# Linear attention followed by a top-two mixture-of-experts feed-forward block

A Trainium2 kernel in raw Bass, and a series of changes to it. Each change is traced through the code, then its result is given.

Phase A runs a software pipeline over batches: `steps(a, n)` projects the 128-token tiles of batch `a` while it finishes attention, output product, second norm and routing of batch `n`. Pool then scatters the routing records into `table`, and phase B gathers rows per expert, runs the two expert products as hi/lo float32r pairs and adds the weighted rows to `out`. All engines are ordered by counting semaphores; some counts have a head start, such as `w1_ready`, which must stand at `RING` = 4 for the four loads ahead of the batch loop. During the last batch, where `a` is `None`, the first expert's `w1` is split out of the four slots of `stage1` by ScalarE (hi) and VectorE (lo), and the first four parts of its `w2` are loaded into `stage2`. The loads printed for that batch make `NT` and `PAIRS` both 8.

## The inputs

The reference program's inputs, by name, type and shape:

~~~text
L0_attn_hidden_states: float32 [4, 1024, 512]
L0_attn_q_w: float32 [512, 512]
L0_attn_q_b: float32 [512]
L0_attn_k_w: float32 [512, 512]
L0_attn_k_b: float32 [512]
L0_attn_v_w: float32 [512, 512]
L0_attn_v_b: float32 [512]
L0_attn_o_w: float32 [512, 512]
L0_attn_o_b: float32 [512]
L0_ffn_gating_w: float32 [512, 8]
L0_ffn_w1: float32 [8, 512, 2048]
L0_ffn_b1: float32 [8, 2048]
L0_ffn_w2: float32 [8, 2048, 512]
L0_ffn_b2: float32 [8, 512]
~~~

## The kernel

This version passes the check below. Parts that the changes do not touch are left out, as marked.

~~~python
from contextlib import ExitStack
import concourse.bass as bass
from concourse import mybir
F32 = mybir.dt.float32
F32R = mybir.dt.float32r
I32 = mybir.dt.int32
ALU = mybir.AluOpType
ACT = mybir.ActivationFunctionType
AX = mybir.AxisListType
P = 128
HEAD_DIM = 32
LN_EPS = 1e-5
Z_EPS = 1e-6
W_EPS = 1e-8
CAPACITY_NUM, CAPACITY_DEN = 5, 4
TOP_K = 2
PAD = 256
def moe_block(nc, x_in, wq_t, bq, wk_t, bk, wv_t, bv, wo_t, bo, gate_w, w1, b1, w2, b2, out):
    B, S, D = x_in.shape
    E, _, HID = w1.shape
    T = B * S
    NT = S // P
    KC = D // P
    G = KC
    HPG = P // HEAD_DIM
    CAP = T * TOP_K * CAPACITY_NUM // (E * CAPACITY_DEN)
    SLOTS = E * CAP
    TT = 256
    HT = TT // P
    TPE = CAP // TT
    MC = HID // P
    PAIRS = MC // 2
    HB = S // 512
    R = NT * E
    ROUTE_STEPS = 38 + NT
    RING = 4
# ... lines 37 to 39 left out
    normed = nc.dram_tensor("normed", [T + PAD, D], F32).ap()
    normed_t = normed[0:T, :].rearrange("(b t p) d -> b t p d", b=B, p=P)
    table = nc.dram_tensor("slot_table", [SLOTS, 2], F32).ap()
    table_t = table.rearrange("(g h p) c -> g p h c", h=HT, p=P)
    ctx = ExitStack()
    with ctx:
        def sb(name, shape, dt=F32, scope=ctx):
            return scope.enter_context(nc.sbuf_tensor(name, shape, dt))
        def sem(name):
            return ctx.enter_context(nc.semaphore(name))
        bank = [ctx.enter_context(nc.psum_tensor(f"bank{i}", [P, 512], F32)) for i in range(8)]
# ... lines 51 to 54 left out
        EXTRA, BEFORE = range(2)
# ... lines 56 to 132 left out
        kvd_done = n_("kvd_done")
        q_full, qt_done, qm_done, qe_done, qp_done = n_("q_full"), n_("qt_done"), n_("qm_done"), n_("qe_done"), n_("qp_done")
        num_full, z_read, z_rec, at_done = n_("num_full"), n_("z_read"), n_("z_rec"), n_("at_done")
        o_full, x1_done = n_("o_full"), n_("x1_done")
        x1_stored = [n_(f"x1_stored{i}") for i in range(2)]
        stats2_done, mv2_done, ve2_done, rstd2_done, x1n_done = n_("stats2_done"), n_("mv2_done"), n_("ve2_done"), n_("rstd2_done"), n_("x1n_done")
        x1n_stored = [n_(f"x1n_stored{i}") for i in range(2)]
        nt_full, nt_done = n_("nt_full"), n_("nt_done")
        lg_full = n_("lg_full")
        route = n_("route")
        lg_exp_in, lg_exp = n_("lg_exp_in"), n_("lg_exp")
        cnt_done, cum_full = n_("cnt_done"), n_("cum_full")
        rec_done = n_("rec_done")
        ids_done = n_("ids_done")
        scattered = [n_(f"scattered{i}") for i in range(4)]
        recs_free = n_("recs_free")
        phase_a = n_("phase_a")
        pb = ExitStack()
        LEAD = 4
        STEPS = LEAD + NT + 6
        W1_STEPS = [j if j < RING else j + 1 for j in range(PAIRS)]
        Z0 = 3 * R
        QC = HB * KC
        N_ATT = B * QC
        def due(batch_, i, count=NT):
            return batch_ is not None and 0 <= i < count
        carrier = n_("carrier")
        planned, plan_ready = n_("planned"), n_("plan_ready")
        def carry(eng):
            eng.sem_inc(carrier, 1)
        def tiles_of(eng, e):
            e_ = slice(e, e + 1) if isinstance(e, int) else bass.ds(e, 1)
            return (eng.value_load(plan[0:1, EXTRA, e_], min_val=0, max_val=TPE - 1),
                    eng.value_load(plan[0:1, BEFORE, e_], min_val=0, max_val=E * TPE))
        def staged(eng, n):
            eng.wait_ge(st_landed[n % 2], 16 * (n // 2 + 1))
        def alloc_b():
            names = {}
            b = lambda name, shape, dt=F32: names.__setitem__(name, sb(name, shape, dt, pb))
            b("w1_hi", [P, KC, HID], F32R)
            b("w1_lo", [P, KC, HID], F32R)
            b("stage2", [P, RING, 1024])
            b("w2_hi", [P, MC, D], F32R)
            b("w2_lo", [P, MC, D], F32R)
# ... lines 177 to 195 left out
        ys, b1_all, b1_cur, b2_cur, tab_g, tab_s = (nb[k] for k in ("ys", "b1_all", "b1_cur", "b2_cur", "tab_g", "tab_s"))
        w1_landed = [n_(f"w1_landed{i}") for i in range(RING)]
        w2_landed = [n_(f"w2_landed{i}") for i in range(RING)]
        w1_split_hi, w1_ready = n_("w1_split_hi"), n_("w1_ready")
        w2_split_hi, w2_ready = n_("w2_split_hi"), n_("w2_ready")
# ... lines 201 to 214 left out
        LAG = 2
        block = ctx.enter_context(nc.Block())
        @block.sync
        def _(sp):
            def load_x(b, i):
                sp.dma_start(xb[:, i, :], xrows[b, i] if isinstance(b, int) else
                             xrows[bass.ds(b, 1), i].rearrange("a p d -> (a p) d")).then_inc(x_landed[i], 16)
            for i in range(2):
# ... lines 223 to 245 left out
            sp.dma_start(table.rearrange("(p s) c -> p s c", p=P), tabinit[:]).then_inc(tab_stored, 16)
            def load_w1(e, j):
                sp.wait_ge(w1_ready, PAIRS * e + j + 1)
                w1v = w1[e] if isinstance(e, int) else w1[bass.ds(e, 1)].rearrange("a d h -> (a d) h")
                sp.dma_start(stage1[:, j % RING, :].rearrange("p (c h) -> p c h", c=KC),
                             w1v[:, 256 * j:256 * (j + 1)].rearrange("(c p) h -> p c h", p=P)) \
                    .then_inc(w1_landed[j % RING], 16)
            def load_w2(e, j):
                sp.wait_ge(w2_ready, PAIRS * e + j + 1)
                w2v = w2[e] if isinstance(e, int) else w2[bass.ds(e, 1)].rearrange("a h d -> (a h) d")
                sp.dma_start(stage2[:, j % RING, :].rearrange("p (c d) -> p c d", c=2),
                             w2v[256 * j:256 * (j + 1), :].rearrange("(c p) d -> p c d", p=P)) \
                    .then_inc(w2_landed[j % RING], 16)
            def batch(b, last):
                for i in range(NT):
                    v = NT * b + i
                    sp.wait_ge(x1_done, v + 1)
                    sp.dma_start(out_t[bass.ds(b, 1), i].rearrange("a p d -> (a p) d"), x1[:, i % 2, :]) \
                        .then_inc(x1_stored[i % 2], 16)
                    if last and i < RING:
                        load_w1(0, RING + i)
                    elif last:
                        if i == RING:
                            sp.wait_ge(q_full, N_ATT)
                        load_w2(0, i - RING)
                    else:
                        sp.dma_start(xb[:, i, :], xrows[bass.ds(b + 1, 1), i].rearrange("a p d -> (a p) d")) \
                            .then_inc(x_landed[i], 16)
                    sp.wait_ge(x1n_done, v + 1)
                    sp.dma_start(normed_t[bass.ds(b, 1), i].rearrange("a p d -> (a p) d"), x1n[:, i % 2, :]) \
                        .then_inc(x1n_stored[i % 2], 16)
            sp.wait_ge(st_lo, 4)
            for j in range(RING):
                load_w1(0, j)
            with sp.Fori(0, B - 1) as b:
                batch(b, False)
            batch(B - 1, True)
            for i in range(2):
                sp.wait_ge(x1_stored[i], 16 * (T // P // 2 + 1))
                sp.wait_ge(x1n_stored[i], 16 * (T // P // 2 + 1))
            def load_tab_g(g):
                sp.dma_start(tab_g[:], table_t[bass.ds(g, 1)].rearrange("a p h c -> (a p) h c")
                             if not isinstance(g, int) else table_t[g]).then_inc(tabg_landed, 16)
            def load_tab_s(g):
                sp.dma_start(tab_s[:], table_t[bass.ds(g, 1)].rearrange("a p h c -> (a p) h c")
                             if not isinstance(g, int) else table_t[g]).then_inc(tabs_landed, 16)
            sp.wait_ge(phase_a, 4)
            load_tab_g(0)
            with nc.allow_non_contiguous_dma(reason="biases laid out by partition"):
                sp.dma_start(b1_all[:], b1.rearrange("e (c p) -> p e c", p=P)).then_inc(b1_landed, 16)
            for j in range(RING, PAIRS):
                load_w2(0, j)
            def tile_loads(g, n, following):
                sp.wait_ge(adds_done, g + 1)
                load_tab_s(n)
                if following is not None:
                    for h in range(HT):
                        sp.wait_ge(gathered[h], 16 * (g + 1))
                    load_tab_g(following)
            def load_b2(e, before):
                sp.wait_ge(y_read, HT * before + 1)
                b2v = b2[e:e + 1, :] if isinstance(e, int) else b2[bass.ds(e, 1), :]
                sp.dma_start(b2_cur[:], b2v.rearrange("a d -> (a d)").partition_broadcast(P)).then_inc(b2_landed, 16)
            def expert(e, more):
                extra, before = tiles_of(sp, e)
                load_b2(e, before)
                if more:
                    for j in range(RING):
                        load_w1(e + 1, j)
                        load_w2(e + 1, j)
                with sp.Fori(0, TPE - 1) as t:
                    with sp.If(t < extra):
                        tile_loads(before + t, e * TPE + t, e * TPE + t + 1)
                tile_loads(before + extra, e * TPE + extra, (e + 1) * TPE if more else None)
                if more:
                    for j in range(RING, PAIRS + 2):
                        if j < PAIRS:
                            load_w1(e + 1, j)
                        if j >= RING + 2:
                            load_w2(e + 1, j - 2)
            with sp.Fori(0, E - 1) as e:
                expert(e, True)
            expert(E - 1, False)
        @block.gpsimd
        def _(pool):
# ... lines 331 to 340 left out
            nc.gpsimd.affine_select(out=headmask[:], in_=headmask[:], compare_op=ALU.is_ge, fill=0.0, base=0,
                                    pattern=[[-HEAD_DIM, HPG], [0, HEAD_DIM]], channel_multiplier=1).then_inc(mask_cut, 1)
            nc.gpsimd.affine_select(out=upper[:], in_=upper[:], compare_op=ALU.is_ge, fill=0.0, base=-1,
                                    pattern=[[1, P]], channel_multiplier=-1).then_inc(const_done, 1)
            pool.wait_ge(mask_cut, 1)
            nc.gpsimd.affine_select(out=headmask[:], in_=headmask[:], compare_op=ALU.is_ge, fill=0.0,
                                    base=HEAD_DIM - 1, pattern=[[HEAD_DIM, HPG], [0, HEAD_DIM]],
                                    channel_multiplier=-1).then_inc(const_done, 1)
            pool.wait_ge(small_landed, 80)
            def norm_scale(v, done, var, tmp_, out_, step_done, ready):
                pool.wait_ge(done, v + 1)
                carry(pool)
                nc.gpsimd.tensor_scalar(tmp_, var, LN_EPS, None, ALU.add).then_inc(step_done, 1)
                pool.wait_ge(step_done, v + 1)
                nc.gpsimd.tensor_tensor(out_, tmp_, nhalf[:], ALU.pow).then_inc(ready, 1)
            def steps(a, n, first=0):
                for s in range(first, STEPS):
                    i = s - LEAD
                    if due(a, i):
                        norm_scale(NT * a + i, mv_done, mv[:, i % 2, 1:2], ve[:, i % 2:i % 2 + 1],
                                   rstd[:, i % 2:i % 2 + 1], ve_done, rstd_done)
                    i = s - LEAD - 1
                    if due(a, i):
                        pool.wait_ge(xn_done, NT * a + i + 1)
                        nc.gpsimd.tensor_tensor(xb[:, i, :], xb[:, i, :], bob[:], ALU.add).then_inc(bo_added, 1)
                    i = s - 2
                    if due(n, i):
                        norm_scale(NT * n + i, mv2_done, mv2[:, 1:2], ve2[:], rstd2[:], ve2_done, rstd2_done)
                if n is not None:
                    scatter(n)
            def scatter(b):
                pool.wait_ge(rec_done, b + 2)
                carry(pool)
                for i in range(NT):
                    for c in range(TOP_K):
                        nc.gpsimd.indirect_dma_start(
                            out=table, out_offset=bass.IndirectOffsetOnAxis(ap=slot_i[:, c, i:i + 1], axis=0),
                            in_=rec[:, c, i, :], in_offset=None, bounds_check=SLOTS - 1, oob_is_err=False,
                        ).then_inc(scattered[(TOP_K * i + c) % 4], 16)
                for q in range(4):
                    pool.wait_ge(scattered[q], 16 * (TOP_K * NT // 4) * (b + 1))
                pool.sem_inc(recs_free, 1)
            pool.sem_inc(recs_free, 1)
            pool.wait_ge(tab_stored, 16)
            steps(0, None, LEAD)
            with pool.Fori(0, B - 1) as b:
                steps(b + 1, b)
            steps(None, B - 1)
            pool.wait_ge(zrow_stored, 64)
            for i in range(2):
                pool.wait_ge(x1n_stored[i], 16 * (T // P // 2 + 1))
                pool.wait_ge(x1_stored[i], 16 * (T // P // 2 + 1))
            pool.drain().then_inc(phase_a, 1)
            def gather(g):
                pool.wait_ge(tabg_landed, 16 * (g + 1))
                pool.wait_ge(et_full, HT * g + 1)
                carry(pool)
                for h in range(HT):
                    nc.gpsimd.indirect_dma_start(
                        out=xg[:, h, :], out_offset=None, in_=normed,
                        in_offset=bass.IndirectOffsetOnAxis(ap=tab_g[:, h, 0:1].bitcast(I32), axis=0),
                    ).then_inc(gathered[h], 16)
            def add_rows(g):
                pool.wait_ge(y_done, HT * (g + 1))
                carry(pool)
                for h in range(HT):
                    nc.gpsimd.indirect_dma_start(
                        out=out, out_offset=bass.IndirectOffsetOnAxis(ap=tab_s[:, h, 0:1].bitcast(I32), axis=0),
                        in_=ys[:, h, :], in_offset=None, compute_op=ALU.add,
                    ).then_inc(added[h], 16)
                for h in range(HT):
                    pool.wait_ge(added[h], 16 * (g + 1))
                pool.sem_inc(adds_done, 1)
# ... lines 414 to 416 left out
            def expert(e, more):
                extra, before = tiles_of(pool, e)
                with pool.Fori(0, TPE - 1) as t:
                    with pool.If(t < extra):
                        gather(before + t + 1)
                        add_rows(before + t)
                if more:
                    gather(before + extra + 1)
                add_rows(before + extra)
# ... lines 426 to 429 left out
        def _(act):
# ... lines 431 to 437 left out
            def split_hi(src, dst, done):
                nc.scalar.activation(dst, src[:].rearrange("p (c t) -> p c t", c=KC), ACT.Copy).then_inc(done, 1)
            def w1_split(e, j):
                act.wait_ge(w1_landed[j % RING], e * (16 * PAIRS // RING) + 16 * (j // RING + 1))
                nc.scalar.activation(w1_hi[:, :, 256 * j:256 * (j + 1)],
                                     stage1[:, j % RING, :].rearrange("p (c h) -> p c h", c=KC), ACT.Copy) \
                    .then_inc(w1_split_hi, 1)
            def steps(a, n, first=0):
                for s in range(first, STEPS):
                    if n is not None and s == NT + 6:
                        act.wait_ge(lg_exp_in, n + 1)
                        nc.scalar.activation(gt[:], gt[:], ACT.Exp).then_inc(lg_exp, 1)
                    c = s - LEAD - 6
                    if due(a, c, QC):
                        v = QC * a + c
                        act.wait_ge(q_full, v + 1)
                        act.wait_ge(qp_done, v + 1)
                        nc.scalar.activation(qt[:], bank[1][:], ACT.Identity, bias=bqt[:, c % KC:c % KC + 1]) \
                            .then_inc(qt_done, 1)
                        act.wait_ge(qm_done, v + 1)
                        nc.scalar.activation(qe[:], qe[:], ACT.Exp).then_inc(qe_done, 1)
                    i = s - LEAD - 3
                    if due(a, i):
                        act.wait_ge(km_done, NT * a + i + 1)
                        nc.scalar.activation(ke[:], ke[:], ACT.Exp).then_inc(ke_done, 1)
                    i = s - 1
                    if due(n, i):
                        v = NT * n + i
                        if i >= 2:
                            act.wait_ge(o_full, v - 1)
                        act.wait_ge(att_full, v + 1)
                        split_hi(bank[7], at_hi[:, i % 2], att_hi_done)
                    i = s - LEAD - 2
                    if due(a, i):
                        act.wait_ge(xt_full, NT * a + i + 1)
                        split_hi(bank[0], xt_hi[:, :, P * i:P * (i + 1)], xt_hi_done)
                    i = s - 4
                    if due(n, i):
                        v = NT * n + i
                        act.wait_ge(nt_full, v + 1)
                        act.wait_ge(lg_full, v + 1)
                        nc.scalar.activation(nt[:], bank[0][:].rearrange("p (c t) -> p c t", c=KC), ACT.Copy) \
                            .then_inc(nt_done, 1)
                    if a is None and s in W1_STEPS:
                        if s == 0:
                            act.wait_ge(q_full, N_ATT)
                        w1_split(0, W1_STEPS.index(s))
            steps(0, None, LEAD)
            with act.Fori(0, B - 1) as b:
                steps(b + 1, b)
            steps(None, B - 1)
            act.drain().then_inc(phase_a, 1)
            def w2_split(e, j):
                act.wait_ge(w2_landed[j % RING], e * (16 * PAIRS // RING) + 16 * (j // RING + 1))
                nc.scalar.activation(w2_hi[:, 2 * j:2 * j + 2, :],
                                     stage2[:, j % RING, :].rearrange("p (c d) -> p c d", c=2), ACT.Copy) \
                    .then_inc(w2_split_hi, 1)
            def w2_used(g, j):
                act.wait_ge(mm2_done, MC * g + 2 * j + 2 + 4)
            def rows_hi(g):
                if not (isinstance(g, int) and g == 0):
                    act.wait_ge(h_full, MC * g)
                for c in range(2):
                    act.wait_ge(et_full, 2 * g + c + 2)
                    nc.scalar.activation(et_hi[:, 2 * c:2 * c + 2, :], et_bank[c][:].rearrange("p (c t) -> p c t", c=2),
                                         ACT.Copy).then_inc(et_split_hi, 1)
            def y_weight(g):
                act.wait_ge(tabs_landed, 16 * (g + 1))
                for h in range(HT):
                    act.wait_ge(y_read, HT * g + h + 2)
                    nc.scalar.activation(ys[:, h, :], ys[:, h, :], ACT.Copy, scale=tab_s[:, h, 1:2]) \
                        .then_inc(y_done, 1)
            def tile(e, g, final, more):
                for mm in range(MC):
# ... lines 512 to 514 left out
                    nc.scalar.activation(h32[:, mm % 2, :], h_bank[mm % 4][:, 0:TT], ACT.Relu,
                                         bias=b1_cur[:, mm:mm + 1]).then_inc(h32_done, 1)
                    if final and more and mm % 2 == 1:
                        j = mm // 2
                        w1_split(e + 1, j)
                        if j >= 2:
                            w2_used(g, j - 2)
                            w2_split(e + 1, j - 2)
                if more or not final:
                    rows_hi(g + 1)
                if final and more:
                    w2_used(g, PAIRS - 2)
                    w2_split(e + 1, PAIRS - 2)
                y_weight(g)
                if final and more:
                    w2_split(e + 1, PAIRS - 1)
            def b1_load(e, before):
                src = b1_all[:, e, :] if isinstance(e, int) else b1_all[:, bass.ds(e, 1), :].rearrange("p a c -> p (a c)")
                act.wait_ge(h32_done, MC * before + 4)
                carry(act)
                nc.scalar.activation(b1_cur[:], src, ACT.Copy).then_inc(b1_copied, 1)
                act.wait_ge(b1_copied, e + 1)
                carry(act)
            act.wait_ge(phase_a, 4)
            for j in range(PAIRS):
                w2_split(0, j)
            act.wait_ge(b1_landed, 16)
            rows_hi(0)
            def expert(e, more):
                extra, before = tiles_of(act, e)
                b1_load(e, before)
                with act.Fori(0, TPE - 1) as t:
                    with act.If(t < extra):
                        tile(e, before + t, False, more)
                tile(e, before + extra, True, more)
# ... lines 550 to 553 left out
        def _(dve):
# ... lines 555 to 578 left out
            dve.wait_ge(ids_done, 4)
            ve_.tensor_scalar(ecap[:], ef[:], float(CAP), None, ALU.mult).then_inc(ids_done, 1)
            dve.wait_ge(ids_done, 5)
            for n, c in enumerate("kvqo"):
# ... lines 583 to 587 left out
            def split_lo(src, dst, hi, done):
                ve_.tensor_tensor(dst, src[:].rearrange("p (c t) -> p c t", c=KC), hi.bitcast(F32),
                                  ALU.subtract).then_inc(done, 1)
            def w1_lo_part(e, j):
                dve.wait_ge(w1_split_hi, PAIRS * e + j + 1)
                ve_.tensor_tensor(w1_lo[:, :, 256 * j:256 * (j + 1)],
                                  stage1[:, j % RING, :].rearrange("p (c h) -> p c h", c=KC),
                                  w1_hi[:, :, 256 * j:256 * (j + 1)].bitcast(F32), ALU.subtract).then_inc(w1_ready, 1)
            def steps(a, n, first=0):
                for s in range(first, STEPS):
# ... lines 598 to 619 left out
                    if due(a, c, QC):
                        v = QC * a + c
                        dve.wait_ge(qt_done, v + 2)
                        dve.wait_ge(qp_done, v + 1)
                        ve_.tensor_scalar(qe[:], qt[:], 0.0, None, ALU.min).then_inc(qm_done, 1)
                    i = s - LEAD - 3
                    if due(a, i):
# ... lines 627 to 648 left out
                    if due(a, i):
# ... lines 650 to 653 left out
                        dve.wait_ge(kt_done, v + 2)
                        ve_.tensor_scalar(ke[:], kt[:], 0.0, None, ALU.min).then_inc(km_done, 1)
                    c = s - LEAD - 6
                    if due(a, c, QC):
# ... lines 658 to 690 left out
                        ve_.tensor_scalar(x1n[:, i % 2, :], x1[:, i % 2, :], mv2[:, 0:1], rstd2[:], ALU.subtract,
                                          ALU.mult).then_inc(x1n_done, 1)
                    i = s - 2
                    if due(n, i):
                        v = NT * n + i
                        dve.wait_ge(o_full, v + 1)
                        if i > 0:
                            dve.wait_ge(x1n_done, v)
                        dve.wait_ge(bo_added, v + 1)
                        dve.wait_ge(x1_stored[i % 2], 16 * (NT // 2 * n + i // 2 + 1))
                        ve_.tensor_tensor(x1[:, i % 2, :], bank[7][:], xb[:, i, :], ALU.add).then_inc(x1_done, 1)
                        dve.wait_ge(x1_done, v + 1)
                        ve_.bn_stats(stats2[:], x1[:, i % 2, :]).then_inc(stats2_done, 1)
                        dve.wait_ge(stats2_done, v + 1)
                        carry(dve)
                        ve_.bn_aggr(mv2[:], stats2[:]).then_inc(mv2_done, 1)
                    if n is not None and s >= NT + 5:
                        (route_logits, route_gates, route_choices, route_records)[s - NT - 5](n) if s < NT + 9 else None
                    if a is None and s in W1_STEPS:
                        w1_lo_part(0, W1_STEPS.index(s))
            PARTS = (2, 6, 8, ROUTE_STEPS - 16)
            def stepper(b, part):
                k = [ROUTE_STEPS * b + sum(PARTS[:part]), 0]
                def step(ins):
                    k[1] += 1
                    ins.then_inc(route, 1)
                    dve.wait_ge(route, k[0] + k[1])
                return step, k
            def col(c):
                return m[:, c, :]
            def wide(ap):
                return ap.unsqueeze(2).to_broadcast([P, NT, E])
            efw = ef[:].unsqueeze(1).to_broadcast([P, NT, E])
            def route_logits(b):
                step, k = stepper(b, 0)
                dve.wait_ge(lg_full, NT * (b + 1) + 1)
                step(ve_.tensor_copy(lg[:], bank[5][:, 0:R].rearrange("p (t e) -> p t e", e=E)))
                step(ve_.tensor_reduce(col(RM), lg[:], AX.X, ALU.max))
                ve_.tensor_tensor(gt[:], lg[:], wide(col(RM)), ALU.subtract).then_inc(lg_exp_in, 1)
                assert k[1] == PARTS[0]
            def choose(step, c):
                step(ve_.tensor_reduce(col(G1 + c), gt[:], AX.X, ALU.max))
                step(ve_.tensor_tensor(tmp[:], gt[:], wide(col(G1 + c)), ALU.not_equal))
                step(ve_.scalar_tensor_tensor(out=tmp[:], in0=tmp[:], scalar=float(E), in1=efw, op0=ALU.mult,
                                              op1=ALU.add))
            def route_gates(b):
                step, k = stepper(b, 1)
                dve.wait_ge(lg_exp, b + 1)
                step(ve_.tensor_reduce(col(RS), gt[:], AX.X, ALU.add))
                step(ve_.reciprocal(col(WS), col(RS)))
                step(ve_.tensor_tensor(gt[:], gt[:], wide(col(WS)), ALU.mult))
                choose(step, 0)
                assert k[1] == PARTS[1]
            def route_choices(b):
                step, k = stepper(b, 2)
                step(ve_.tensor_reduce(col(I1), tmp[:], AX.X, ALU.min))
                step(ve_.tensor_tensor(oh[:, 0], efw, wide(col(I1)), ALU.is_equal))
                step(ve_.scalar_tensor_tensor(out=gt[:], in0=oh[:, 0], scalar=-2.0, in1=gt[:], op0=ALU.mult,
                                              op1=ALU.add))
                choose(step, 1)
                step(ve_.tensor_reduce(col(I1), tmp[:], AX.X, ALU.min))
                step(ve_.tensor_tensor(oh[:, 1], efw, wide(col(I1)), ALU.is_equal))
                ve_.tensor_tensor(cnt[:], oh[:, 0], oh[:, 1], ALU.add).then_inc(cnt_done, 1)
                assert k[1] == PARTS[2]
            def route_records(b):
# ... lines 756 to 764 left out
                step(ve_.tensor_tensor(col(WS), col(G1), col(G2), ALU.add))
                step(ve_.tensor_scalar(col(WS), col(WS), W_EPS, None, ALU.add))
                step(ve_.reciprocal(col(WS), col(WS)))
                for c in range(TOP_K):
# ... lines 769 to 781 left out
                assert k[1] == PARTS[3], k[1]
                last.then_inc(rec_done, 1)
            steps(0, None, LEAD)
            with dve.Fori(0, B - 1) as b:
# ... lines 786 to 788 left out
            def planning(ins):
                k[0] += 1
                ins.then_inc(planned, 1)
                dve.wait_ge(planned, k[0])
# ... lines 793 to 803 left out
            def w2_lo_part(e, j):
                dve.wait_ge(w2_split_hi, PAIRS * e + j + 1)
                ve_.tensor_tensor(w2_lo[:, 2 * j:2 * j + 2, :],
                                  stage2[:, j % RING, :].rearrange("p (c d) -> p c d", c=2),
                                  w2_hi[:, 2 * j:2 * j + 2, :].bitcast(F32), ALU.subtract).then_inc(w2_ready, 1)
            def rows_lo(g):
                for c in range(2):
                    dve.wait_ge(et_split_hi, 2 * g + c + 1)
                    ve_.tensor_tensor(et_lo[:, 2 * c:2 * c + 2, :], et_bank[c][:].rearrange("p (c t) -> p c t", c=2),
                                      et_hi[:, 2 * c:2 * c + 2, :].bitcast(F32), ALU.subtract).then_inc(et_ready, 1)
            def y_bias(e, g):
                dve.wait_ge(b2_landed, 16 * (e + 1))
                dve.wait_ge(adds_done, g + 1)
                for h in range(HT):
                    dve.wait_ge(mm2_done, MC * (g + 1) + 4)
                    ve_.tensor_tensor(ys[:, h, :], y_bank[h][:], b2_cur[:], ALU.add).then_inc(y_read, 1)
# ... lines 820 to 844 left out
            def expert(e, more):
                extra, before = tiles_of(dve, e)
                with dve.Fori(0, TPE - 1) as t:
                    with dve.If(t < extra):
                        tile(e, before + t, False, more)
                tile(e, before + extra, True, more)
# ... lines 851 to 854 left out
        def _(pe):
# ... lines 856 to 862 left out
            def product(out_, left, right, n, first=True, last=True):
                for c in range(n):
                    lh, ll = left(c)
                    rh, rl = right(c)
                    mm_(out_, lh, rh, start=(first and c == 0), stop=False)
                    mm_(out_, lh, rl, start=False, stop=False)
                    ins = mm_(out_, ll, rh, start=False, stop=(last and c == n - 1))
                return ins
            def turn(dst, src):
                for c in range(KC):
                    ins = nc.tensor.transpose(dst[:, P * c:P * (c + 1)], src[:, P * c:P * (c + 1)], ident[:])
                return ins
            def steps(a, n, first=0):
                for s in range(first, STEPS):
# ... lines 877 to 882 left out
                    if due(a, c, QC):
# ... lines 884 to 889 left out
                        product(bank[1][:], lambda k: (whi["q"][:, k, P * o:P * (o + 1)], wlo["q"][:, k, P * o:P * (o + 1)]),
                                lambda k: (xt_hi[:, k, 512 * h:512 * (h + 1)], xt_lo[:, k, 512 * h:512 * (h + 1)]),
                                KC).then_inc(q_full, 1)
                    i = s - LEAD - 3
                    toks = lambda k: (xt_hi[:, k, P * i:P * (i + 1)], xt_lo[:, k, P * i:P * (i + 1)])
# ... lines 895 to 901 left out
                    if due(n, i):
# ... lines 903 to 907 left out
                        if i == 0:
                            pe.wait_ge(rec_done, n + 1)
                        for g in range(G):
                            q_ = qp[:, g, P * i:P * (i + 1)]
                            mm_(bank[5][:, Z0 + HPG * g:Z0 + HPG * (g + 1)], q_, ksd[:, g, :], start=True, stop=True)
                            ins = mm_(bank[6][:, P * g:P * (g + 1)], q_, kvd[:, g, :], start=True, stop=True)
                        ins.then_inc(num_full, 1)
# ... lines 915 to 922 left out
                    if due(n, i):
# ... lines 924 to 927 left out
                        if i >= 2:
                            pe.wait_ge(x1_done, v - 1)
                        turn(bank[7], at[:]).then_inc(att_full, 1)
                    i = s - LEAD - 4
                    if due(a, i):
# ... lines 933 to 935 left out
                        for g in range(G):
                            dst = bank[3 + g // 2][:, (P + 1) * (g % 2):(P + 1) * (g % 2 + 1)]
                            ins = mm_(dst, kp[:, i % 2, P * g:P * (g + 1)], vx[:, i % 2, g, :],
                                      start=(i == 0 and g % 2 == 0), stop=(i == NT - 1), skip_group_check=True)
                        ins.then_inc(kv_acc, 1)
                    i = s - LEAD - 2
                    if due(a, i):
                        v = NT * a + i
                        pe.wait_ge(xn_done, v + 1)
                        pe.wait_ge(xt_lo_done, v + 1)
                        if due(n, s - 5):
                            pe.wait_ge(nt_done, NT * n + s - 5 + 1)
                        turn(bank[0], xn[:, i % 2, :]).then_inc(xt_full, 1)
                    i = s - 2
                    if due(n, i):
                        v = NT * n + i
                        pe.wait_ge(st_lo, 4)
                        pe.wait_ge(att_lo_done, v + min(NT - 1 - i, 1) + 1)
                        if i == NT - 1:
                            pe.wait_ge(x1_done, v)
                        product(bank[7][:], lambda k: (at_hi[:, i % 2, k, :], at_lo[:, i % 2, k, :]),
                                lambda k: (whi["o"][:, k, :], wlo["o"][:, k, :]), KC).then_inc(o_full, 1)
                    i = s - 4
                    if due(n, i):
                        v = NT * n + i
                        pe.wait_ge(x1n_done, v + 1)
                        if i > 0:
                            pe.wait_ge(nt_done, v)
                        if due(a, s - LEAD - 2):
                            pe.wait_ge(xt_lo_done, NT * a + s - LEAD - 2 + 2)
                        turn(bank[0], x1n[:, i % 2, :]).then_inc(nt_full, 1)
                    i = s - 5
                    if due(n, i):
                        pe.wait_ge(nt_done, NT * n + i + 1)
                        pe.wait_ge(z_read, NT * n + min(s, NT - 1) + 2)
                        for k in range(KC):
                            ins = mm_(bank[5][:, E * i:E * (i + 1)], nt[:, k, :], gw[:, k, :], start=(k == 0),
                                      stop=(k == KC - 1))
                        ins.then_inc(lg_full, 1)
            steps(0, None, LEAD)
            with pe.Fori(0, B - 1) as b:
                steps(b + 1, b)
            steps(None, B - 1)
            pe.drain().then_inc(phase_a, 1)
            def rows(g):
                for h in range(HT):
                    pe.wait_ge(gathered[h], 16 * (g + 1))
                if not (isinstance(g, int) and g == 0):
                    pe.wait_ge(et_ready, 2 * g)
                for c in range(2):
                    for k in range(2):
                        for h in range(HT):
                            ins = nc.tensor.transpose(et_bank[c][:, TT * k + P * h:TT * k + P * (h + 1)],
                                                      xg[:, h, P * (2 * c + k):P * (2 * c + k + 1)], ident[:])
                    ins.then_inc(et_full, 1)
            def tile(e, g, more):
                for mm in range(MC + LAG):
                    if mm < MC:
                        if mm % 2 == 0:
                            pe.wait_ge(w1_ready, PAIRS * e + mm // 2 + 1 + RING)
                        pe.wait_ge(h32_done, MC * g + mm + 1)
                        if mm == 0:
                            pe.wait_ge(et_ready, 2 * g + 2)
                        cols = slice(P * mm, P * (mm + 1))
                        product(h_bank[mm % 4][:, 0:TT], lambda k: (w1_hi[:, k, cols], w1_lo[:, k, cols]),
                                lambda k: (et_hi[:, k, :], et_lo[:, k, :]), KC).then_inc(h_full, 1)
                    if mm == MC // 2 and more:
                        rows(g + 1)
                    n = mm - LAG
                    if n >= 0:
                        if n % 2 == 0:
                            pe.wait_ge(w2_ready, PAIRS * e + n // 2 + 1 + RING)
                        pe.wait_ge(h_ready, MC * g + n + 3)
                        if n == 0:
# ... lines 1010 to 1018 left out
            def expert(e, more):
                extra, before = tiles_of(pe, e)
                with pe.Fori(0, TPE - 1) as t:
                    with pe.If(t < extra):
                        tile(e, before + t, True)
                tile(e, before + extra, more)
# ... lines 1025 to 1027 left out
_INS = ["hidden_states", "q_w", "q_b", "k_w", "k_b", "v_w", "v_b", "o_w", "o_b"]
_FFN = ["gating_w", "w1", "b1", "w2", "b2"]
def kernel(**inputs):
# ... lines 1031 to 1036 left out
    for name in [f"L0_attn_{n}" for n in _INS] + [f"L0_ffn_{n}" for n in _FFN]:
# ... lines 1038 to 1042 left out
        args.append(nc.dram_tensor(f"{name}_dram", a.shape, _mybir.dt.from_np(a.dtype), kind="ExternalInput").ap())
    x = inputs["L0_attn_hidden_states"]
    b, s, d = x.shape
    out = nc.dram_tensor("out_dram", (b * s + PAD, d), _mybir.dt.float32, kind="ExternalOutput").ap()
# ... lines 1047 to 1050 left out
~~~

## The check

Each version is built for the chip and then run in the instruction-level simulator with its race detector on. The run must end, and the outputs must be finite and agree with the reference within bounds. A version can fail by a data race (a PSUM bank conflict among them), a semaphore race, a deadlock, NaN or inf, wrong values, a read of memory that it has not written, or a refusal by the build. The simulator fills memory that was never written with NaN and refuses most reads of bytes that still belong to an earlier tile.

## Change 1, to the kernel above

~~~diff
--- before.py
+++ after.py
@@ -151,6 +151,7 @@
         LEAD = 4
         STEPS = LEAD + NT + 6
         W1_STEPS = [j if j < RING else j + 1 for j in range(PAIRS)]
+        W = P + HPG
         Z0 = 3 * R
         QC = HB * KC
         N_ATT = B * QC
@@ -369,14 +370,14 @@
                 if n is not None:
                     scatter(n)
             def scatter(b):
-                pool.wait_ge(rec_done, b + 2)
-                carry(pool)
-                for i in range(NT):
-                    for c in range(TOP_K):
+                for c in range(TOP_K):
+                    pool.wait_ge(rec_done, TOP_K * b + c + 1)
+                    carry(pool)
+                    for i in range(NT):
                         nc.gpsimd.indirect_dma_start(
                             out=table, out_offset=bass.IndirectOffsetOnAxis(ap=slot_i[:, c, i:i + 1], axis=0),
                             in_=rec[:, c, i, :], in_offset=None, bounds_check=SLOTS - 1, oob_is_err=False,
-                        ).then_inc(scattered[(TOP_K * i + c) % 4], 16)
+                        ).then_inc(scattered[(NT * c + i) % 4], 16)
                 for q in range(4):
                     pool.wait_ge(scattered[q], 16 * (TOP_K * NT // 4) * (b + 1))
                 pool.sem_inc(recs_free, 1)
~~~

The change makes `scatter` issue its indirect DMAs one choice at a time, with a `rec_done` wait before each choice and a new index into `scattered`, and it defines an unused `W`. Two things are to be checked: whether each `scattered[q]` still receives the count that the closing waits expect, and whether `rec_done` reaches `TOP_K * b + c + 1` only once that choice's `rec` and `slot_i` are written.

With `NT` = 8 the sum `NT * c + i`, taken modulo 4, runs over 0 to 7 for c = 0 and 8 to 15 for c = 1. Each of the four semaphores is named four times per batch, and the closing wait asks for `16 * (TOP_K * NT // 4)`, which is 64 more per batch. That place holds.

`rec_done` rises once per batch, through `last.then_inc(rec_done, 1)`, after both choices. It stands at 1 before any record exists: TensorE's `pe.wait_ge(rec_done, n + 1)` for n = 0 precedes the logits from which `route_records(0)` works. For b = 0 and c = 0 the new wait asks for exactly 1, so the head start alone satisfies it. Pool's earlier waits in `steps` name `mv_done`, `xn_done`, `mv2_done` and its own `ve_done` and `ve2_done`, never a routing count, while VectorE calls `route_records` only at s = 16.

The first indirect DMA therefore takes its offsets from `slot_i[:, 0, 0:1]` before they are written. With B above 1, batch B - 1 also asks for 2B of B + 1 increments; that hang lies behind this read.

Verdict: it reads memory that it has not written, or goes out of bounds.

Result: the version read memory that it had not written, or went out of bounds.

~~~text
RuntimeError: Attempt to read data for sbuf tensor slot_i (id: 70) accessed memory that's uninitialized
~~~

## Change 2, to the kernel above

~~~diff
--- before.py
+++ after.py
@@ -478,10 +478,10 @@
                         act.wait_ge(lg_full, v + 1)
                         nc.scalar.activation(nt[:], bank[0][:].rearrange("p (c t) -> p c t", c=KC), ACT.Copy) \
                             .then_inc(nt_done, 1)
-                    if a is None and s in W1_STEPS:
+                    if a is None and s < PAIRS:
                         if s == 0:
                             act.wait_ge(q_full, N_ATT)
-                        w1_split(0, W1_STEPS.index(s))
+                        w1_split(0, s)
             steps(0, None, LEAD)
             with act.Fori(0, B - 1) as b:
                 steps(b + 1, b)
~~~

The change makes the ScalarE `steps` call `w1_split(0, s)` at every step below `PAIRS`, in place of the steps listed in `W1_STEPS`. Two things are to be checked: whether each `w1_landed` wait can be met by a `load_w1` that depends on no later ScalarE work, and whether each `stage1` slot keeps its data until `w1_lo_part`, still called at `W1_STEPS`, has read it.

Parts 4 + k (k = 0 to 3) now stand at the end of ScalarE's steps 4 + k. Each waits for `load_w1(0, 4 + k)`, which SP issues after `x1_done` of tile k, `x1n_done` of tile k - 1 and `w1_ready` at k + 5. In that step ScalarE has already passed `att_full` of tile k + 3, whose transposes follow `pe.wait_ge(x1_done, v - 1)`, covering tiles up to k + 1. It has also passed `nt_full` of tile k, which follows that tile's `x1n_done`. With its head start of 4, `w1_ready` needs only `w1_lo_part(0, k)`, VectorE's step k. No later ScalarE work is in the chain.

In the printed lines a `stage1` slot is overwritten only by `load_w1`. Load j of expert 0, from j = 4 on, asks for j + 1, so part j - 4 has been read by `w1_lo_part`. `load_w1(1, j)` asks for 9 + j, so part j + 4 is done. `w1_lo_part` itself follows `w1_split_hi`, so ScalarE's read is covered too. VectorE still reads parts 4 to 7 at steps 5 to 8; their refill, `load_w1(1, j)`, also stands behind SP's `phase_a` wait.

Verdict: it passes the check.

Result: the version passed the check.

## Change 3, on top of change 2

~~~diff
--- before.py
+++ after.py
@@ -706,8 +706,8 @@
                         ve_.bn_aggr(mv2[:], stats2[:]).then_inc(mv2_done, 1)
                     if n is not None and s >= NT + 5:
                         (route_logits, route_gates, route_choices, route_records)[s - NT - 5](n) if s < NT + 9 else None
-                    if a is None and s in W1_STEPS:
-                        w1_lo_part(0, W1_STEPS.index(s))
+                    if a is None and s < PAIRS:
+                        w1_lo_part(0, s)
             PARTS = (2, 6, 8, ROUTE_STEPS - 16)
             def stepper(b, part):
                 k = [ROUTE_STEPS * b + sum(PARTS[:part]), 0]
~~~

The change makes the VectorE `steps` call `w1_lo_part(0, s)` at every step below `PAIRS`, in place of the steps listed in `W1_STEPS`. Two things are to be checked: whether every write to `w1_lo` comes after the last use of any earlier buffer in those bytes, and whether each `w1_split_hi` wait can be met without work that VectorE issues later.

Every `w1_lo_part` waits for `w1_split_hi`, and ScalarE's part 0 stands behind `act.wait_ge(q_full, N_ATT)`. The eight q products of a batch fill steps 10 to 17, the last of `STEPS`, and matmuls complete in program order, as the Trainium skill's TensorE page states. In `steps(None, B - 1)` every `due(a, ...)` is False, so no buffer of the projections alone is used again. Parts 4 to 7 move to steps 4 to 7, still behind that fence, each in its own 256 columns.

VectorE's step s now ends on ScalarE's step s. For s = 4 + k the load needs `x1_done` of tile k, `x1n_done` of tile k - 1 and `w1_lo_part(0, k)`, all issued earlier. ScalarE's split of tile s - 1 is done once VectorE's x1 of tile s - 2 has passed `o_full`, because that product waits for `att_lo_done` of tile s - 1. `nt_full` needs x1n of tile s - 4, already passed. `lg_full` needs no logits of this batch at step 4; at 5, 6 and 7 the top kernel's `W1_STEPS` already ended VectorE's step behind that wait.

Verdict: it passes the check.

Result: the version passed the check.

## Change 4, on top of change 3

~~~diff
--- before.py
+++ after.py
@@ -150,7 +150,6 @@
         pb = ExitStack()
         LEAD = 4
         STEPS = LEAD + NT + 6
-        W1_STEPS = [j if j < RING else j + 1 for j in range(PAIRS)]
         Z0 = 3 * R
         QC = HB * KC
         N_ATT = B * QC
@@ -263,11 +262,11 @@
                     sp.dma_start(out_t[bass.ds(b, 1), i].rearrange("a p d -> (a p) d"), x1[:, i % 2, :]) \
                         .then_inc(x1_stored[i % 2], 16)
                     if last and i < RING:
-                        load_w1(0, RING + i)
+                        if i == 0:
+                            sp.wait_ge(q_full, N_ATT)
+                        load_w2(0, i)
                     elif last:
-                        if i == RING:
-                            sp.wait_ge(q_full, N_ATT)
-                        load_w2(0, i - RING)
+                        load_w1(0, i)
                     else:
                         sp.dma_start(xb[:, i, :], xrows[bass.ds(b + 1, 1), i].rearrange("a p d -> (a p) d")) \
                             .then_inc(x_landed[i], 16)
@@ -951,8 +950,6 @@
                         v = NT * n + i
                         pe.wait_ge(st_lo, 4)
                         pe.wait_ge(att_lo_done, v + min(NT - 1 - i, 1) + 1)
-                        if i == NT - 1:
-                            pe.wait_ge(x1_done, v)
                         product(bank[7][:], lambda k: (at_hi[:, i % 2, k, :], at_lo[:, i % 2, k, :]),
                                 lambda k: (whi["o"][:, k, :], wlo["o"][:, k, :]), KC).then_inc(o_full, 1)
                     i = s - 4
~~~

The change makes the last `batch` issue `load_w2` in its first `RING` iterations and `load_w1` afterwards, removes `W1_STEPS`, and drops TensorE's `x1_done` wait before the last output product. Two things are to be checked: whether `w1_split` gets each `w1_landed` count without holding up the `x1_done` that `load_w1` follows, and whether `bank[7]` is read into `x1` before the last product overwrites it.

In the last batch SP issues `load_w1(0, i)` for i = 4 to 7, so part 4 follows `x1_done` of tile 4. ScalarE asks for it in step 4, with `w1_landed[0]` at 32. The x1 of tile 4 needs `o_full` of tile 4, whose product reads `at_hi` of tile 4, and ScalarE splits that tile (`i = s - 1`) in step 5. This circle is closed, but it lies under `a is None`, behind the loops `sp.Fori(0, B - 1)` and `act.Fori(0, B - 1)`.

The removed wait served every batch. In step 8 TensorE writes the product of tile 6 to `bank[7]`, and VectorE adds `bank[7][:]` to `xb[:, 6, :]`. In step 9 no tile is left to transpose into `bank[7]`; the last `pe.wait_ge(x1_done, v - 1)`, for tile 7, covered tiles 0 to 5. The product of tile 7 waits for `st_lo` and for `att_lo_done` at v + 1, a count that the product of tile 6 had already awaited.

No wait printed for TensorE ahead of that product names the x1 of tile 6, so TensorE may write the bank while VectorE still reads tile 6, which the Trainium skill's PSUM page calls a collision. A looped batch reaches step 9 before the last batch starts, so this fault is met first.

Verdict: it fails with a data race.

Result: the version failed with a data race.

~~~text
PsumBankConflict: PSUM bank conflict (core 0): PE WRITE(bank7) and the earlier DVE READ(bank7) both use PSUM bank 7, partitions 0-31, and nothing orders them: the earlier instruction is DVE instruction #178 and engine PE is only synchronized with DVE instructions through #176. Two engines may not access one 2048-byte PSUM bank within the same 32-partition quadrant at the same time, reads included and whether or not their bytes overlap (here partitions 0-127 on DVE and 0-127 on PE): the bank is one single-ported RAM per partition and the hardware does not arbitrate. On trn2 the NEFF runs to completion and NRT reports TRAINIUM_NC_ERROR_TYPE_PSUM_COLLISION (NRT_EXEC_COMPLETED_WITH_ERR, code 1004), a colliding read can return corrupted data and a colliding Activation or DVE write is mostly dropped; measured for every pairing of a PE write, an Activation read or write and a DVE read or write in one block, clean across quadrants and across banks. Order the two with a semaphore wait, or put them on different banks. (neuron-cc's scheduler fences such pairs, in a pass concourse does not run; Tile serializes the accesses to each PSUM bank.)
[cut]
~~~
